# A change to a kernel

A Trainium2 kernel in Tile. Each change is traced through the code before it is run; then its result is given, and at the end why.

## The kernel

This version passes the check below. Parts that the changes do not touch are left out, as marked.

~~~python
import math
from contextlib import ExitStack
import concourse.bass as bass
import concourse.tile as tile
from concourse import mybir
from concourse._compat import with_exitstack
from concourse.masks import make_identity
F32 = mybir.dt.float32
BF16 = mybir.dt.bfloat16
I32 = mybir.dt.int32
U8 = mybir.dt.uint8
AF = mybir.ActivationFunctionType
OP = mybir.AluOpType
PSUM = bass.MemoryType.PSUM
P = 128
NEG0 = -1e9
NEG1 = -1e30
EPS_HEAD = 1e-6
EPS = 1e-5
LOW = 1e-30
HIGH = 1e20
@with_exitstack
def fast_path(
    ctx: ExitStack,
    tc: tile.TileContext,
    x: bass.AP,
    adj: bass.AP,
    w0: bass.AP,
    a_src: bass.AP,
    a_dst: bass.AP,
    bias0: bass.AP,
    lng0: bass.AP,
    lnb0: bass.AP,
    gamma1: bass.AP,
    beta1: bass.AP,
    gamma2: bass.AP,
    beta2: bass.AP,
    w1: bass.AP,
    b1: bass.AP,
    w2: bass.AP,
    b2: bass.AP,
    out: bass.AP,
    ok: bass.AP,
):
    nc = tc.nc
    B, N, D = x.shape
    H0, _, HO = w0.shape
    T = a_src.shape[2]
    DFF = w1.shape[1]
    H1 = 8
    HD = D // H1
    NB = N // P
    DC = D // P
    FC = DFF // P
# ... lines 55 to 102 stand in the diff
        return t
    bias0_r = rows(bias0, "bias0_r")
    lng0_r = rows(lng0, "lng0_r")
    lnb0_r = rows(lnb0, "lnb0_r")
    g1_r = rows(gamma1, "g1_r")
    be1_r = rows(beta1, "be1_r")
    g2_r = rows(gamma2, "g2_r")
    be2_r = rows(beta2, "be2_r")
    b2_r = rows(b2, "b2_r")
    w1_sb = const.tile([P, DC, DFF], F32, name="w1_sb")
    nc.scalar.dma_start(w1_sb, w1.rearrange("(c p) f -> p c f", p=P))
    w2_sb = const.tile([P, FC, D], F32, name="w2_sb")
# ... lines 115 to 131 stand in the diff
        t = two.tile([P, D], F32, name="na")
# ... lines 133 to 264 stand in the diff
            tiles = [ps_s.tile([P, 2, HALF], F32, name="ps") for _ in range(2)]
            for e in range(QUAD):
                q = e * HD
                nc.tensor.matmul(
                    tiles[e // 2][:, e % 2, :],
                    nT[q : q + HD, quad, keys],
                    nT[q : q + HD, quad, cols],
                    start=True,
# ... lines 273 to 282 stand in the diff
        def products(acc, ps, quad, jb):
            for pair in range(2):
                for e in range(2):
                    nc.tensor.matmul(
                        acc[pair][e * VW : (e + 1) * VW, :],
                        v1[:, jb, quad * QUAD + pair * 2 + e, :],
                        ps[pair][:, e, :],
                        start=jb == 0,
# ... lines 291 to 297 stand in the diff
                for jb in range(NB):
                    now = ps
                    if jb + 1 < NB:
                        ps = scores(n, quad, jb + 1)
                    products(acc, now, quad, jb)
                for pair in range(2):
                    nc.vector.tensor_copy(oT[:, quad * 2 + pair, :], acc[pair])
            for q in range(BPH):
                k = n * BPH + q
                pt = ps_t.tile([P, H1 // 2, P], F32, name="pt")
# ... lines 308 to 318 stand in the diff
        nc.vector.tensor_mul(o, av[:, :, 0:HD], rinv[:, :, None].to_broadcast([P, H1, HD]))
        of = o.rearrange("p h e -> p (h e)")
        nc.gpsimd.tensor_add(of, of, x1[:, k, :])
        nc.gpsimd.tensor_add(xs[:, k, :], x1[:, k, :], b2_r)
        nc.gpsimd.tensor_add(xs[:, k, :], xs[:, k, :], of)
        y = two.tile([P, 1, D], F32, name="y")
        norm_affine(y[:, 0, :], of, g2_r, be2_r)
        pt = ps_t.tile([P, BPH, P], F32, name="pt")
# ... lines 327 to 332 stand in the diff
            hid = one.tile([P, FC, HALF], F32, name="big")
            for f in range(FC):
                ph = ps_s.tile([P, HALF], F32, name="ps")
                for c in range(DC):
                    nc.tensor.matmul(
                        ph, w1_sb[:, c, f * P : (f + 1) * P], yT[:, c, cols], start=c == 0, stop=c == DC - 1
                    )
                nc.scalar.activation(hid[:, f, :], ph, AF.Gelu, bias=b1_sb[:, f : f + 1], scale=1.0)
            for q in range(BPH):
                k = n * BPH + q
                po = ps_o.tile([P, D], F32, name="po")
                for f in range(FC):
                    nc.tensor.matmul(
                        po, hid[:, f, q * P : (q + 1) * P], w2_sb[:, f, :], start=f == 0, stop=f == FC - 1
                    )
                z = two.tile([P, D], F32, name="z")
# ... lines 349 to 416 stand in the diff
    tc: tile.TileContext,
    x: bass.AP,
    adj: bass.AP,
    w0: bass.AP,
    a_src: bass.AP,
    a_dst: bass.AP,
    bias0: bass.AP,
    lng0: bass.AP,
    lnb0: bass.AP,
    gamma1: bass.AP,
    beta1: bass.AP,
    gamma2: bass.AP,
    beta2: bass.AP,
    w1: bass.AP,
    b1: bass.AP,
    w2: bass.AP,
    b2: bass.AP,
    out: bass.AP,
):
    nc = tc.nc
    B, N, D = x.shape
    H0, _, HO = w0.shape
    T = a_src.shape[2]
    DFF = w1.shape[1]
    H1 = 8
    HD = D // H1
    NB = N // P
    DC = D // P
    FC = DFF // P
    HALF = 512
    NH = N // HALF
    BPH = HALF // P
    R = H0 * T
    G = 32
    SCALE1 = 1.0 / math.sqrt(HD)
    assert H0 * HO == D and R <= G and DC * P == D and NB * P == N
    const = ctx.enter_context(tc.tile_pool(name="const", bufs=1))
    one = ctx.enter_context(tc.tile_pool(name="one", bufs=1))
    two = ctx.enter_context(tc.tile_pool(name="two", bufs=2))
    three = ctx.enter_context(tc.tile_pool(name="three", bufs=3))
    small = ctx.enter_context(tc.tile_pool(name="small", bufs=4))
    ps_s = ctx.enter_context(tc.tile_pool(name="ps_s", bufs=2, space=PSUM))
    ps_t = ctx.enter_context(tc.tile_pool(name="ps_t", bufs=2, space=PSUM))
    ps_o = ctx.enter_context(tc.tile_pool(name="ps_o", bufs=2, space=PSUM))
    ident = const.tile([P, P], F32, name="ident")
    make_identity(nc, ident)
    sel = const.tile([3 * G, R], BF16, name="sel")
    nc.vector.memset(sel, 0.0)
    for g in range(3):
        nc.vector.tensor_copy(sel[g * G : g * G + R, :], ident[g * G : g * G + R, g * G : g * G + R])
    mhalf = const.tile([P, H0], F32, name="mhalf")
    nc.vector.memset(mhalf, -0.5)
    w0_sb = const.tile([P, DC, H0, HO], F32, name="w0_sb")
    for c in range(DC):
        nc.scalar.dma_start(w0_sb[:, c], w0[:, c * P : (c + 1) * P, :].rearrange("h p e -> p h e"))
    w0f = w0_sb.rearrange("p c h e -> p c (h e)")
    avec = []
    for name, src in (("asrc", a_src), ("adst", a_dst)):
        a = const.tile([P, DC, 3 * G], F32, name=name)
        nc.vector.memset(a, 0.0)
        for h in range(H0):
            c, q = divmod(h * HO, P)
            nc.scalar.dma_start(a[q : q + HO, c, h * T : (h + 1) * T], src[h])
        for g in range(1, 3):
            nc.vector.tensor_copy(a[:, :, g * G : g * G + R], a[:, :, 0:R])
        avec.append(a)
    def rows(src, name):
        t = const.tile([P, D], F32, name=name)
        nc.scalar.dma_start(t, bass.AP(tensor=src.tensor, offset=src.offset, ap=[[0, P], [1, D]]))
        return t
    bias0_r = rows(bias0, "bias0_r")
    lng0_r = rows(lng0, "lng0_r")
    lnb0_r = rows(lnb0, "lnb0_r")
    g1_r = rows(gamma1, "g1_r")
    be1_r = rows(beta1, "be1_r")
    g2_r = rows(gamma2, "g2_r")
    be2_r = rows(beta2, "be2_r")
    b2_r = rows(b2, "b2_r")
    w1_sb = const.tile([P, DC, DFF], F32, name="w1_sb")
    nc.scalar.dma_start(w1_sb, w1.rearrange("(c p) f -> p c f", p=P))
    w2_sb = const.tile([P, FC, D], F32, name="w2_sb")
    nc.scalar.dma_start(w2_sb, w2.rearrange("(c p) d -> p c d", p=P))
    b1_sb = const.tile([P, FC], F32, name="b1_sb")
    nc.scalar.dma_start(b1_sb, b1.rearrange("c p -> p c"))
    def rstd(var, eps, n):
        v = small.tile([P, n], F32, name=f"v{n}")
        nc.vector.tensor_scalar(v, var, eps, None, op0=OP.add)
        r = small.tile([P, n], F32, name=f"r{n}")
        nc.gpsimd.tensor_tensor(r, v, mhalf[:, :n], op=OP.pow)
        return r
    def normalise(dst, src):
        st = small.tile([P, 6], F32, name="st")
        nc.vector.bn_stats(st, src)
        mv = small.tile([P, 2], F32, name="mv")
        nc.vector.bn_aggr(mv, st)
        r = rstd(mv[:, 1:2], EPS, 1)
        nc.vector.tensor_scalar(dst, src, mv[:, 0:1], r, op0=OP.subtract, op1=OP.mult)
    def norm_affine(dst, src, g, b):
        t = two.tile([P, D], F32, name="na")
        normalise(t, src)
        nc.gpsimd.tensor_mul(t, t, g)
        nc.gpsimd.tensor_add(dst, t, b)
    def transpose_rows(dst, src, k):
        pt = ps_t.tile([P, BPH, P], F32, name="pt")
        for c in range(DC):
            nc.tensor.transpose(pt[:, c, :], src[:, k, c * P : (c + 1) * P], ident)
        nc.scalar.copy(dst[:, :, k * P : (k + 1) * P], pt[:, :DC, :])
    def prepare(xb):
        xT = two.tile([P, DC, N], F32, name="fT")
        for k in range(NB):
            transpose_rows(xT, xb, k)
        h = one.tile([P, NB, D], F32, name="h")
        for k in range(NB):
            ph = ps_o.tile([P, D], F32, name="po")
            for c in range(DC):
                nc.tensor.matmul(ph, xT[:, c, k * P : (k + 1) * P], w0f[:, c, :], start=c == 0, stop=c == DC - 1)
            nc.vector.tensor_copy(h[:, k, :], ph)
        hT = one.tile([P, DC, N], F32, name="big")
        for m in range(DC):
            ph = ps_s.tile([P, N], F32, name="ps")
            for n in range(NH):
                cols = slice(n * HALF, (n + 1) * HALF)
                for c in range(DC):
                    nc.tensor.matmul(
                        ph[:, cols], w0f[:, c, m * P : (m + 1) * P], xT[:, c, cols], start=c == 0, stop=c == DC - 1
                    )
            nc.scalar.copy(hT[:, m, :], ph)
        parts = []
        for name, a in zip(("es3", "ed3"), avec):
            pe = ps_s.tile([P, N], F32, name="ps")
            for n in range(NH):
                cols = slice(n * HALF, (n + 1) * HALF)
                for c in range(DC):
                    nc.tensor.matmul(pe[: 3 * G, cols], a[:, c, :], hT[:, c, cols], start=c == 0, stop=c == DC - 1)
            e3 = two.tile([3 * G, N], BF16, name=name)
            rest = one.tile([3 * G, N], F32, name="rest")
            nc.scalar.copy(e3, pe[: 3 * G, :])
            for g in (1, 2):
                s = slice(g * G, (g + 1) * G)
                nc.vector.tensor_sub(rest[s], pe[s, :], e3[s])
                nc.vector.tensor_copy(e3[s], rest[s])
            s = slice(2 * G, 3 * G)
            nc.vector.tensor_sub(rest[s], rest[s], e3[s])
            nc.vector.tensor_copy(e3[s], rest[s])
            parts.append(e3)
        return h, parts[0], parts[1]
    def masks(b, k, neg1):
        ak = two.tile([P, N], I32, name="ak")
        nc.sync.dma_start(ak, adj[b, k * P : (k + 1) * P, :])
        mt = two.tile([P, T, N], U8, name="mt")
        for t in range(T):
            nc.gpsimd.tensor_scalar(mt[:, t, :], ak, float(t + 1), None, op0=OP.is_equal)
        neg0 = two.tile([P, N], F32, name="neg0")
        nc.gpsimd.tensor_scalar(neg0, ak, 0.0, NEG0, op0=OP.is_equal, op1=OP.mult)
        nc.gpsimd.tensor_scalar(neg1[:, k, :], ak, 0.0, NEG1, op0=OP.is_le, op1=OP.mult)
        return mt, neg0
    def logits0(k, hd, es3, ed3, mt, neg0, sums):
        w = two.tile([P, N], F32, name="w")
        for t in range(T):
            yield
            r = hd * T + t
            e = ps_s.tile([P, N], F32, name="ps")
            for n in range(NH):
                cols = slice(n * HALF, (n + 1) * HALF)
                nc.tensor.matmul(
                    e[:, cols], sel[:, r : r + 1].to_broadcast([3 * G, P]), ed3[:, cols], start=True, stop=False
                )
                nc.tensor.matmul(
                    e[:, cols],
                    es3[:, k * P : (k + 1) * P],
                    sel[:, r : r + 1].to_broadcast([3 * G, HALF]),
                    start=False,
                    stop=True,
                )
            if t == 0:
                nc.vector.tensor_mul(w, e, mt[:, t, :])
            else:
                nc.vector.copy_predicated(w, mt[:, t, :], e)
        p = three.tile([P, N], F32, name="p")
        nc.vector.scalar_tensor_tensor(p, w, 0.01, w, op0=OP.mult, op1=OP.max)
        mx = small.tile([P, 1], F32, name="mx")
        nc.vector.tensor_tensor_reduce(p, p, neg0, 1.0, -3e38, OP.add, OP.max, mx)
        nmx = small.tile([P, 1], F32, name="nmx")
        nc.vector.tensor_scalar(nmx, mx, -1.0, None, op0=OP.mult)
        nc.scalar.activation(p, p, AF.Exp, bias=nmx, scale=1.0, accum_out=sums[:, hd : hd + 1])
        return p
    def after0(k, av, sums, xb, h, x1, nrm):
        rinv = small.tile([P, H0], F32, name="rinv0")
        nc.vector.reciprocal(rinv, sums)
        o = two.tile([P, H0, HO], F32, name="o")
        nc.vector.tensor_mul(o, av, rinv[:, :, None].to_broadcast([P, H0, HO]))
        of = o.rearrange("p h e -> p (h e)")
        nc.gpsimd.tensor_add(of, of, bias0_r)
        nc.vector.scalar_tensor_tensor(of, of, 0.0, h[:, k, :], op0=OP.max, op1=OP.add)
        mv = small.tile([P, H0, 2], F32, name="mv0")
        for hd in range(H0):
            st = small.tile([P, 6], F32, name="st")
            nc.vector.bn_stats(st, o[:, hd, :])
            nc.vector.bn_aggr(mv[:, hd, :], st)
        r = rstd(mv[:, :, 1], EPS_HEAD, H0)
        nc.vector.tensor_sub(o, o, mv[:, :, 0:1].to_broadcast([P, H0, HO]))
        nc.vector.tensor_mul(o, o, r[:, :, None].to_broadcast([P, H0, HO]))
        nc.gpsimd.tensor_mul(of, of, lng0_r)
        nc.gpsimd.tensor_add(of, of, lnb0_r)
        nc.gpsimd.tensor_add(of, of, xb[:, k, :])
        normalise(x1[:, k, :], of)
        norm_affine(nrm[:, k, :], x1[:, k, :], g1_r, be1_r)
    def logits1(k, hd, nT, neg1, sums, mxs):
        c, q = divmod(hd * HD, P)
        s = ps_s.tile([P, N], F32, name="ps")
        for n in range(NH):
            cols = slice(n * HALF, (n + 1) * HALF)
# ... lines 629 to 632 left out
        mx = mxs[:, hd : hd + 1]
        nc.vector.tensor_tensor_reduce(p, s, neg1[:, k, :], SCALE1, -3e38, OP.add, OP.max, mx)
        nmx = small.tile([P, 1], F32, name="nmx")
        nc.vector.tensor_scalar(nmx, mx, -1.0, None, op0=OP.mult)
        nc.scalar.activation(p, p, AF.Exp, bias=nmx, scale=1.0, accum_out=sums[:, hd : hd + 1])
        return p
    def after1(k, av, sums, mxs, x1, xs, yT):
        edge = small.tile([P, H1], F32, name="edge")
        nc.vector.tensor_scalar(edge, mxs, NEG1 / 10, None, op0=OP.is_gt)
        rinv = small.tile([P, H1], F32, name="rinv1")
# ... lines 643 to 648 left out
        of = o.rearrange("p h e -> p (h e)")
# ... lines 650 to 654 left out
        pt = ps_t.tile([P, BPH, P], F32, name="pt")
# ... lines 656 to 661 left out
            hid = one.tile([P, FC, HALF], F32, name="big")
            for f in range(FC):
                ph = ps_s.tile([P, HALF], F32, name="ps")
# ... lines 665 to 671 left out
                po = ps_o.tile([P, D], F32, name="po")
# ... lines 673 to 680 left out
    def attention(nheads, width, front, values, after):
        todo = [(k, hd) for k in range(NB) for hd in range(nheads)]
        acc, weights, turned = {}, {}, {}
        def products(k, hd):
            if hd == 0:
                acc[k] = ps_o.tile([P, nheads, width], F32, name="po")
            pT = turned.pop((k, hd))
            for j in range(NB):
                nc.tensor.matmul(
                    acc[k][:, hd, :],
                    pT[:, j, :],
                    values[:, j, hd * width : (hd + 1) * width],
                    start=j == 0,
                    stop=j == NB - 1,
                )
                if j % BPH == BPH - 1:
                    yield
            if hd == nheads - 1:
                after(k, acc.pop(k))
        def turn(k, hd):
            p = weights.pop((k, hd))
            pT = turned[k, hd] = three.tile([P, NB, P], F32, name="pT")
            for g in range(NH):
                pt = ps_t.tile([P, BPH, P], F32, name="pt")
                for q in range(BPH):
                    j = g * BPH + q
                    nc.tensor.transpose(pt[:, q, :], p[:, j * P : (j + 1) * P], ident)
                nc.scalar.copy(pT[:, g * BPH : (g + 1) * BPH, :], pt)
                yield
        def logits(k, hd):
            weights[k, hd] = yield from front(k, hd)
        stages = (logits, turn, products)
        for i in range(len(todo) + len(stages) - 1):
            running = [f(*todo[i - s]) for s, f in enumerate(stages) if 0 <= i - s < len(todo)]
            while running:
                running = [r for r in running if next(r, running) is not running]
    with tc.For_i(0, B) as b:
        xb = two.tile([P, NB, D], F32, name="xb")
        nc.sync.dma_start(xb, x[b].rearrange("(k p) d -> p k d", p=P))
        h, es3, ed3 = prepare(xb)
        neg1 = one.tile([P, NB, N], BF16, name="neg1")
        x1 = one.tile([P, NB, D], F32, name="x1")
        nrm = one.tile([P, NB, D], F32, name="nrm")
        nT = two.tile([P, DC, N], F32, name="fT")
        sums, mxs, extra = {}, {}, {}
        def front0(k, hd):
            if hd == 0:
                extra[k] = masks(b, k, neg1)
                sums[k] = small.tile([P, H0], F32, name="sums0")
            return (yield from logits0(k, hd, es3, ed3, *extra[k], sums[k]))
        def done0(k, av):
            after0(k, av, sums.pop(k), xb, h, x1, nrm)
            transpose_rows(nT, nrm, k)
        attention(H0, HO, front0, h, done0)
        xs = one.tile([P, NB, D], F32, name="xs")
        yT = two.tile([P, DC, N], F32, name="fT")
# ... lines 737 to 747 left out
def tile_two_graph_layers(ctx: ExitStack, tc: tile.TileContext, *args: bass.AP):
    nc = tc.nc
    pool = ctx.enter_context(tc.tile_pool(name="outcome", bufs=1))
    ok = pool.tile([P, 1], F32, name="ok")
    fast_path(tc, *args, ok)
    verdict = pool.tile([1, 1], I32, name="verdict")
    with tc.tile_pool(name="ps_v", bufs=1, space=PSUM) as ps_v, tc.tile_pool(name="sb_v", bufs=1) as sb_v:
        ident = sb_v.tile([P, P], F32, name="ident_v")
# ... lines 756 to 758 left out
        least = sb_v.tile([1, 1], F32, name="least")
        nc.vector.tensor_reduce(least, row, axis=mybir.AxisListType.X, op=OP.min)
# ... lines 761 to 771 left out
def kernel(**inputs):
# ... lines 773 to 783 left out
    for name in _INS:
        a = _np.ascontiguousarray(laid[name])
        arrays[f"in_{name}_dram"] = a
        args.append(nc.dram_tensor(f"in_{name}_dram", a.shape, _mybir.dt.from_np(a.dtype), kind="ExternalInput").ap())
    shape = tuple(laid["x"].shape)
    args.append(nc.dram_tensor("out_0_dram", shape, F32, kind="ExternalOutput").ap())
# ... lines 790 to 793 left out
~~~

## The check

Each version is built for the chip and then run in the instruction-level simulator with its race detector on. The run must end, and the outputs must be finite and agree with the reference within bounds. A version can fail by a data race, a semaphore race, a deadlock, NaN or inf, wrong values, a read of memory that it has not written, or a refusal by the build. The simulator fills memory that was never written with NaN and refuses most reads of bytes that still belong to an earlier tile. Tile gives a tile its slot at its first write; tiles of one tag take their slots in the order in which the code first writes them, while other ready work may be reordered; a deadlock over slots is found when the kernel is built.

## Change 1, to the kernel above

~~~diff
--- before.py
+++ after.py
@@ -55,48 +55,58 @@
     HALF = 512
     NH = N // HALF
     BPH = HALF // P
-    R = H0 * T
-    G = 32
+    Q = 32
+    PAIR = 2
+    GB = 2
     VW = 64
     SCALE1 = 1.0 / math.sqrt(HD)
-    assert H0 * HO == D and R <= G and DC * P == D and NB * P == N
+    assert H0 * HO == D and PAIR * HO == P and H0 * Q == P and DC * P == D and NB * P == N
     const = ctx.enter_context(tc.tile_pool(name="const", bufs=1))
     one = ctx.enter_context(tc.tile_pool(name="one", bufs=1))
     two = ctx.enter_context(tc.tile_pool(name="two", bufs=2))
     three = ctx.enter_context(tc.tile_pool(name="three", bufs=3))
+    five = ctx.enter_context(tc.tile_pool(name="five", bufs=5))
     small = ctx.enter_context(tc.tile_pool(name="small", bufs=4))
     ps_s = ctx.enter_context(tc.tile_pool(name="ps_s", bufs=2, space=PSUM))
     ps_t = ctx.enter_context(tc.tile_pool(name="ps_t", bufs=2, space=PSUM))
     ps_o = ctx.enter_context(tc.tile_pool(name="ps_o", bufs=2, space=PSUM))
     ident = const.tile([P, P], F32, name="ident")
     make_identity(nc, ident)
-    sel = const.tile([3 * G, R], BF16, name="sel")
-    nc.vector.memset(sel, 0.0)
-    for g in range(3):
-        nc.vector.tensor_copy(sel[g * G : g * G + R, :], ident[g * G : g * G + R, g * G : g * G + R])
     identb = const.tile([P, P], BF16, name="identb")
     nc.vector.tensor_copy(identb, ident)
+    minus = const.tile([P, P], BF16, name="minus")
+    nc.vector.tensor_scalar(minus, ident, -1.0, None, op0=OP.mult)
+    far = const.tile([P, 1], F32, name="far")
+    nc.vector.memset(far, -NEG1)
+    spread = const.tile([P, P], F32, name="spread")
+    nc.vector.memset(spread, 0.0)
+    for h in range(H0):
+        nc.vector.memset(spread[h * Q : h * Q + 1, :], 1.0)
     v1 = const.tile([P, NB, H1, VW], F32, name="v1")
     nc.vector.memset(v1, 0.0)
     nc.vector.memset(v1[:, :, :, HD : HD + 1], 1.0)
-    okr = const.tile([P, NB * H1], F32, name="okr")
+    mhalf = const.tile([P, GB * H0], F32, name="mhalf")
+    nc.vector.memset(mhalf, -0.5)
+    NR = NB * (H1 + 2 * H0)
+    okr = const.tile([P, NR], F32, name="okr")
     nc.vector.memset(okr, 1.0)
-    mhalf = const.tile([P, H0], F32, name="mhalf")
-    nc.vector.memset(mhalf, -0.5)
-    w0_sb = const.tile([P, DC, H0, HO], F32, name="w0_sb")
+    types = const.tile([P, B * NB], F32, name="types")
+    w0e = const.tile([P, DC, D + H0], F32, name="w0e")
     for c in range(DC):
-        nc.scalar.dma_start(w0_sb[:, c], w0[:, c * P : (c + 1) * P, :].rearrange("h p e -> p h e"))
-    w0f = w0_sb.rearrange("p c h e -> p c (h e)")
-    avec = []
-    for name, src in (("asrc", a_src), ("adst", a_dst)):
-        a = const.tile([P, DC, 3 * G], F32, name=name)
-        nc.vector.memset(a, 0.0)
         for h in range(H0):
-            c, q = divmod(h * HO, P)
-            nc.scalar.dma_start(a[q : q + HO, c, h * T : (h + 1) * T], src[h])
-        for g in range(1, 3):
-            nc.vector.tensor_copy(a[:, :, g * G : g * G + R], a[:, :, 0:R])
-        avec.append(a)
+            nc.scalar.dma_start(w0e[:, c, h * HO : (h + 1) * HO], w0[h, c * P : (c + 1) * P, :])
+    wsrc = const.tile([P, DC, P], F32, name="wsrc")
+    nc.vector.memset(wsrc, 0.0)
+    for src, dst in ((a_src, wsrc.rearrange("p c (h q) -> p c h q", q=Q)[:, :, :, 0]), (a_dst, w0e[:, :, D : D + H0])):
+        a = one.tile([P, H0, HO, T], F32, name="big")
+        nc.scalar.dma_start(
+            a.rearrange("p h e t -> p (h e t)"),
+            bass.AP(tensor=src.tensor, offset=src.offset, ap=[[0, P], [1, H0 * HO * T]]),
+        )
+        for c in range(DC):
+            t = two.tile([P, H0, HO], F32, name="nrm")
+            nc.vector.tensor_mul(t, w0e[:, c, 0:D].rearrange("p (h e) -> p h e", e=HO), a[:, :, :, 0])
+            nc.vector.tensor_reduce(dst[:, c, :], t, axis=mybir.AxisListType.X, op=OP.add)
     def rows(src, name):
         t = const.tile([P, D], F32, name=name)
         nc.scalar.dma_start(t, bass.AP(tensor=src.tensor, offset=src.offset, ap=[[0, P], [1, D]]))
@@ -115,17 +125,21 @@
     nc.scalar.dma_start(w2_sb, w2.rearrange("(c p) d -> p c d", p=P))
     b1_sb = const.tile([P, FC], F32, name="b1_sb")
     nc.scalar.dma_start(b1_sb, b1.rearrange("c p -> p c"))
+    def power(src, n, name):
+        r = small.tile([P, n], F32, name=name)
+        nc.gpsimd.tensor_tensor(r, src, mhalf[:, :n], op=OP.pow)
+        return r
     def rstd(var, eps, n):
         v = small.tile([P, n], F32, name=f"v{n}")
         nc.vector.tensor_scalar(v, var, eps, None, op0=OP.add)
-        r = small.tile([P, n], F32, name=f"r{n}")
-        nc.gpsimd.tensor_tensor(r, v, mhalf[:, :n], op=OP.pow)
-        return r
-    def normalise(dst, src):
+        return power(v, n, f"r{n}")
+    def statistics(src, mv):
         st = small.tile([P, 6], F32, name="st")
         nc.vector.bn_stats(st, src)
+        nc.vector.bn_aggr(mv, st)
+    def normalise(dst, src):
         mv = small.tile([P, 2], F32, name="mv")
-        nc.vector.bn_aggr(mv, st)
+        statistics(src, mv)
         r = rstd(mv[:, 1:2], EPS, 1)
         nc.vector.tensor_scalar(dst, src, mv[:, 0:1], r, op0=OP.subtract, op1=OP.mult)
     def norm_affine(dst, src, g, b):
@@ -133,132 +147,186 @@
         normalise(t, src)
         nc.gpsimd.tensor_mul(t, t, g)
         nc.gpsimd.tensor_add(dst, t, b)
-    def transpose_rows(dst, srcs, k):
-        pt = ps_t.tile([P, BPH, P], F32, name="pt")
-        for c in range(DC):
-            nc.tensor.transpose(pt[:, c, :], srcs[c], ident)
-        nc.scalar.copy(dst[:, :, k * P : (k + 1) * P], pt[:, :DC, :])
+    def transpose_rows(dst, src, k):
+        pt = ps_t.tile([P, DC, GB, P], F32, name="pt")
+        for g in range(GB):
+            for c in range(DC):
+                nc.tensor.transpose(pt[:, c, g, :], src[:, g, c * P : (c + 1) * P], ident)
+        nc.scalar.copy(dst[:, :, k * P : (k + GB) * P], pt.rearrange("p c g q -> p c (g q)"))
     xbs = {}
     def load_x(b):
         xbs[b] = one.tile([P, NB, D], F32, name="xb")
         nc.sync.dma_start(xbs[b], x[b].rearrange("(k p) d -> p k d", p=P))
-    def prepare(xb):
-        xT = two.tile([P, DC, N], F32, name="fT")
-        for k in range(NB):
-            transpose_rows(xT, [xb[:, k, c * P : (c + 1) * P] for c in range(DC)], k)
-        h = one.tile([P, NB, D], F32, name="h")
-        for k in range(NB):
-            ph = ps_o.tile([P, D], F32, name="po")
-            for c in range(DC):
-                nc.tensor.matmul(ph, xT[:, c, k * P : (k + 1) * P], w0f[:, c, :], start=c == 0, stop=c == DC - 1)
-            nc.vector.tensor_copy(h[:, k, :], ph)
-        hT = one.tile([P, DC, N], F32, name="big")
-        for m in range(DC):
-            ph = ps_s.tile([P, N], F32, name="ps")
-            for n in range(NH):
-                cols = slice(n * HALF, (n + 1) * HALF)
-                for c in range(DC):
-                    nc.tensor.matmul(
-                        ph[:, cols], w0f[:, c, m * P : (m + 1) * P], xT[:, c, cols], start=c == 0, stop=c == DC - 1
-                    )
-            nc.scalar.copy(hT[:, m, :], ph)
-        parts = []
-        for name, a in zip(("es3", "ed3"), avec):
-            pe = ps_s.tile([P, N], F32, name="ps")
-            for n in range(NH):
-                cols = slice(n * HALF, (n + 1) * HALF)
-                for c in range(DC):
-                    nc.tensor.matmul(pe[: 3 * G, cols], a[:, c, :], hT[:, c, cols], start=c == 0, stop=c == DC - 1)
-            e3 = one.tile([3 * G, N], BF16, name=name)
-            rest = two.tile([P, N], F32, name="w")[: 3 * G]
-            nc.scalar.copy(e3, pe[: 3 * G, :])
-            for g in (1, 2):
-                s = slice(g * G, (g + 1) * G)
-                nc.vector.tensor_sub(rest[s], pe[s, :], e3[s])
-                nc.vector.tensor_copy(e3[s], rest[s])
-            s = slice(2 * G, 3 * G)
-            nc.vector.tensor_sub(rest[s], rest[s], e3[s])
-            nc.vector.tensor_copy(e3[s], rest[s])
-            parts.append(e3)
-        return h, parts[0], parts[1]
     adj_blocks = {}
     def load_adj(i):
         b, k = divmod(i, NB)
         if b < B:
-            ak = adj_blocks[i] = two.tile([P, N], I32, name="ak")
-            nc.sync.dma_start(ak, adj[b, k * P : (k + 1) * P, :])
-    def masks(b, k, neg1):
-        ak = adj_blocks.pop(b * NB + k)
-        mt = two.tile([P, T, N], U8, name="mt")
-        for t in range(T):
-            nc.gpsimd.tensor_scalar(mt[:, t, :], ak, float(t + 1), None, op0=OP.is_equal)
-        neg0 = two.tile([P, N], F32, name="neg0")
-        nc.gpsimd.tensor_scalar(neg0, ak, 0.0, NEG0, op0=OP.is_equal, op1=OP.mult)
-        edge = two.tile([P, N], BF16, name="edge")
-        nc.gpsimd.tensor_scalar(edge, ak, 0.0, None, op0=OP.is_gt)
-        pt = ps_t.tile([P, NB, P], BF16, name="pt")
-        for j in range(NB):
-            nc.tensor.transpose(pt[:, j, :], edge[:, j * P : (j + 1) * P], identb)
-        nc.scalar.activation(neg1[:, :, k * P : (k + 1) * P], pt, AF.Copy, bias=NEG1, scale=-NEG1)
-        load_adj(b * NB + k + 2)
-        return mt, neg0
-    def logits0(k, hd, es3, ed3, mt, neg0, sums):
-        w = two.tile([P, N], F32, name="w")
-        for t in range(T):
-            yield
-            r = hd * T + t
-            e = ps_s.tile([P, N], F32, name="ps")
+            ak = adj_blocks[i] = three.tile([P, N], BF16, name="ak")
+            nc.gpsimd.dma_start(ak, adj[b, k * P : (k + 1) * P, :])
+    def prepare(xb, factors):
+        xT = one.tile([P, DC, N], F32, name="fT")
+        for k in range(0, NB, GB):
+            transpose_rows(xT, xb[:, k : k + GB, :], k)
+        es = ps_s.tile([P, NH, HALF], F32, name="ps")
+        for n in range(NH):
+            for c in range(DC):
+                nc.tensor.matmul(
+                    es[:, n, :], wsrc[:, c, :], xT[:, c, n * HALF : (n + 1) * HALF], start=c == 0, stop=c == DC - 1
+                )
+        esr = one.tile([P, NH, HALF], F32, name="x1")
+        nc.scalar.copy(esr, es)
+        h = one.tile([P, NB, D + H0], F32, name="h")
+        for k in range(NB):
+            ph = ps_o.tile([P, D + H0], F32, name="po")
+            for c in range(DC):
+                nc.tensor.matmul(ph, xT[:, c, k * P : (k + 1) * P], w0e[:, c, :], start=c == 0, stop=c == DC - 1)
+            nc.vector.tensor_copy(h[:, k, :], ph)
+        cb = one.tile([P, H0, N], F32, name="big")
+        for pair in range(H0 // PAIR):
+            pbs = [ps_s.tile([P, NH, HALF], F32, name="ps") for _ in range(PAIR)]
             for n in range(NH):
-                cols = slice(n * HALF, (n + 1) * HALF)
-                nc.tensor.matmul(
-                    e[:, cols], sel[:, r : r + 1].to_broadcast([3 * G, P]), ed3[:, cols], start=True, stop=False
+                for e in range(PAIR):
+                    q = slice((pair * PAIR + e) * Q, (pair * PAIR + e + 1) * Q)
+                    nc.tensor.matmul(pbs[e][:, n, :], spread[q, :], esr[q, n, :], start=True, stop=True)
+            for e in range(PAIR):
+                nc.scalar.activation(
+                    cb[:, pair * PAIR + e, :], pbs[e].rearrange("p n q -> p (n q)"), AF.Exp, scale=0.99
                 )
-                nc.tensor.matmul(
-                    e[:, cols],
-                    es3[:, k * P : (k + 1) * P],
-                    sel[:, r : r + 1].to_broadcast([3 * G, HALF]),
-                    start=False,
-                    stop=True,
-                )
-            if t == 0:
-                nc.vector.tensor_mul(w, e, mt[:, t, :])
-            else:
-                nc.vector.copy_predicated(w, mt[:, t, :], e)
-        p = three.tile([P, N], F32, name="p")
-        nc.vector.scalar_tensor_tensor(p, w, 0.01, w, op0=OP.mult, op1=OP.max)
-        mx = small.tile([P, 1], F32, name="mx")
-        nc.vector.tensor_tensor_reduce(p, p, neg0, 1.0, -3e38, OP.add, OP.max, mx)
-        nmx = small.tile([P, 1], F32, name="nmx")
-        nc.vector.tensor_scalar(nmx, mx, -1.0, None, op0=OP.mult)
-        nc.scalar.activation(p, p, AF.Exp, bias=nmx, scale=1.0, accum_out=sums[:, hd : hd + 1])
-        return p
-    def after0(k, av, sums, xb, h, x1):
-        rinv = small.tile([P, H0], F32, name="rinv0")
-        nc.vector.reciprocal(rinv, sums)
-        o = two.tile([P, H0, HO], F32, name="o")
-        nc.vector.tensor_mul(o, av, rinv[:, :, None].to_broadcast([P, H0, HO]))
-        of = o.rearrange("p h e -> p (h e)")
-        nc.gpsimd.tensor_add(of, of, bias0_r)
-        nc.vector.scalar_tensor_tensor(of, of, 0.0, h[:, k, :], op0=OP.max, op1=OP.add)
-        mv = small.tile([P, H0, 2], F32, name="mv0")
-        for hd in range(H0):
-            st = small.tile([P, 6], F32, name="st")
-            nc.vector.bn_stats(st, o[:, hd, :])
-            nc.vector.bn_aggr(mv[:, hd, :], st)
-        r = rstd(mv[:, :, 1], EPS_HEAD, H0)
-        nc.vector.tensor_sub(o, o, mv[:, :, 0:1].to_broadcast([P, H0, HO]))
-        nc.vector.tensor_mul(o, o, r[:, :, None].to_broadcast([P, H0, HO]))
-        nc.gpsimd.tensor_mul(of, of, lng0_r)
-        nc.gpsimd.tensor_add(of, of, lnb0_r)
-        nc.gpsimd.tensor_add(of, of, xb[:, k, :])
-        normalise(x1[:, k, :], of)
-        nrm = two.tile([P, D], F32, name="nrm")
-        norm_affine(nrm, x1[:, k, :], g1_r, be1_r)
-        nc.gpsimd.tensor_copy(v1[:, k, :, 0:HD], nrm.rearrange("p (h e) -> p h e", e=HD))
-        return nrm
-    def attention1(nT, negm, x1, xs, yT):
+        ed = h[:, :, D : D + H0]
+        nc.scalar.activation(factors, ed, AF.Exp)
+        dinv = one.tile([P, NB, H0], F32, name="dinv")
+        nc.scalar.activation(dinv, ed, AF.Exp, scale=-0.99)
+        v0 = one.tile([P, NB, H0, HO], F32, name="v0")
+        for k in range(NB):
+            nc.gpsimd.tensor_mul(
+                v0[:, k],
+                h[:, k, 0:D].rearrange("p (h e) -> p h e", e=HO),
+                factors[:, k, :, None].to_broadcast([P, H0, HO]),
+            )
+        for k in range(NB):
+            nc.gpsimd.tensor_add(xb[:, k, :], xb[:, k, :], lnb0_r)
+        return h, v0, cb, dinv
+    def masks(b):
+        mask = one.tile([P, NB, N], BF16, name="mask")
+        gap = one.tile([P, NB, N], BF16, name="gap")
+        for k in range(NB):
+            i = b * NB + k
+            ak = adj_blocks.pop(i)
+            pt = ps_t.tile([P, NB, P], BF16, name="pt")
+            for j in range(NB):
+                nc.tensor.transpose(pt[:, j, :], ak[:, j * P : (j + 1) * P], identb)
+            nc.vector.tensor_copy(mask[:, :, k * P : (k + 1) * P], pt)
+            nc.scalar.activation(gap[:, :, k * P : (k + 1) * P], pt, AF.Relu, bias=far, scale=NEG1)
+            nc.scalar.activation(ak, ak, AF.Square, bias=mhalf[:, 0:1], accum_out=types[:, i : i + 1])
+            load_adj(i + 3)
+        return mask, gap
+    def attention0(v0, cb, dinv, factors, mask, rinv, after):
+        for n in range(NH):
+            cols = slice(n * HALF, (n + 1) * HALF)
+            oT = two.tile([P, H0 // PAIR, HALF], F32, name="oT0")
+            for pair in range(H0 // PAIR):
+                acc = ps_s.tile([P, 2, HALF], F32, name="ps")
+                for j2 in range(0, NB, 2):
+                    ps = {}
+                    for jb in (j2, j2 + 1):
+                        p = ps[jb] = five.tile([P, PAIR, HALF], F32, name="p")
+                        for e in range(PAIR):
+                            hd = pair * PAIR + e
+                            nc.vector.scalar_tensor_tensor(
+                                p[:, e, :],
+                                cb[:, hd, cols],
+                                dinv[:, jb, hd : hd + 1],
+                                mask[:, jb, cols],
+                                op0=OP.max,
+                                op1=OP.mult,
+                            )
+                        for e in range(PAIR):
+                            for q in range(HO // Q):
+                                at = e * HO + q * Q
+                                nc.tensor.matmul(
+                                    acc[at : at + Q, 0, :],
+                                    v0[:, jb, pair * PAIR + e, q * Q : (q + 1) * Q],
+                                    ps[jb][:, e, :],
+                                    start=jb == 0,
+                                    stop=jb == NB - 1,
+                                )
+                    for e in range(PAIR):
+                        for jb in (j2, j2 + 1):
+                            at = e * HO + (jb - j2) * Q
+                            nc.tensor.matmul(
+                                acc[at : at + Q, 1, :],
+                                factors[:, jb, pair * PAIR + e : pair * PAIR + e + 1].to_broadcast([P, Q]),
+                                ps[jb][:, e, :],
+                                start=j2 == 0,
+                                stop=j2 == NB - 2,
+                            )
+                nc.scalar.copy(oT[:, pair, :], acc[:, 0, :])
+                sT = two.tile([P, HALF], F32, name="sT")
+                nc.vector.tensor_copy(sT, acc[:, 1, :])
+                pt = ps_t.tile([P, BPH, P], F32, name="pt")
+                for q in range(BPH):
+                    nc.tensor.transpose(pt[:, q, :], sT[:, q * P : (q + 1) * P], ident)
+                parts = pt.rearrange("p k (e i z) -> p k e i z", e=PAIR, z=Q)
+                sums = small.tile([P, BPH, PAIR], F32, name="sums")
+                nc.vector.tensor_copy(sums, parts[:, :, :, 0, 0])
+                nc.vector.tensor_add(sums, sums, parts[:, :, :, 1, 0])
+                nc.vector.reciprocal(rinv[:, n * BPH : (n + 1) * BPH, pair * PAIR : (pair + 1) * PAIR], sums)
+            for q in range(0, BPH, GB):
+                pt = ps_t.tile([P, GB, D], F32, name="pt")
+                for g in range(GB):
+                    for pair in range(H0 // PAIR):
+                        nc.tensor.transpose(
+                            pt[:, g, pair * P : (pair + 1) * P], oT[:, pair, (q + g) * P : (q + g + 1) * P], ident
+                        )
+                after(n * BPH + q, pt)
+    def after0(k, pt, rinv, xl, h, x1, nT):
+        blocks = slice(k, k + GB)
+        heads = [P, GB * H0, HO]
+        o = two.tile([P, GB, D], F32, name="o0")
+        oh = o.rearrange("p g (h e) -> p (g h) e", e=HO)
+        nc.vector.tensor_mul(
+            oh,
+            pt.rearrange("p g (h e) -> p (g h) e", e=HO),
+            rinv[:, blocks, :].rearrange("p g h -> p (g h)")[:, :, None].to_broadcast(heads),
+        )
+        nc.gpsimd.tensor_add(o, o, bias0_r[:, None, :].to_broadcast([P, GB, D]))
+        nc.vector.scalar_tensor_tensor(o, o, 0.0, h[:, blocks, 0:D], op0=OP.max, op1=OP.add)
+        s = small.tile([P, GB * H0], F32, name="s0")
+        nc.vector.tensor_reduce(s, oh, axis=mybir.AxisListType.X, op=OP.add)
+        nc.vector.scalar_tensor_tensor(
+            oh, s[:, :, None].to_broadcast(heads), -1.0 / HO, oh, op0=OP.mult, op1=OP.add
+        )
+        sq = two.tile([P, GB, D], F32, name="sq")
+        nc.scalar.activation(sq, o, AF.Square)
+        v = small.tile([P, GB * H0], F32, name="v0s")
+        nc.vector.tensor_reduce(v, sq.rearrange("p g (h e) -> p (g h) e", e=HO), axis=mybir.AxisListType.X, op=OP.add)
+        nc.vector.tensor_scalar(v, v, 1.0 / HO, EPS_HEAD, op0=OP.mult, op1=OP.add)
+        r = power(v, GB * H0, "r0")
+        nc.vector.tensor_mul(oh, oh, r[:, :, None].to_broadcast(heads))
+        nc.gpsimd.tensor_mul(o, o, lng0_r[:, None, :].to_broadcast([P, GB, D]))
+        nc.vector.tensor_add(o, o, xl[:, blocks, :])
+        mv = small.tile([P, GB, 2], F32, name="mv0")
+        for g in range(GB):
+            statistics(o[:, g, :], mv[:, g, :])
+        r = rstd(mv[:, :, 1], EPS, GB)
+        u = small.tile([P, GB], F32, name="u")
+        nc.vector.tensor_mul(u, r, r)
+        nc.vector.tensor_mul(u, u, mv[:, :, 1])
+        r1 = rstd(u, EPS, GB)
+        nrm = two.tile([P, GB, D], F32, name="nrm")
+        for g in range(GB):
+            nc.vector.tensor_scalar(
+                x1[:, k + g, :], o[:, g, :], mv[:, g, 0:1], r[:, g : g + 1], op0=OP.subtract, op1=OP.mult
+            )
+            nc.vector.scalar_tensor_tensor(
+                nrm[:, g, :], x1[:, k + g, :], r1[:, g : g + 1], g1_r, op0=OP.mult, op1=OP.mult
+            )
+        nc.gpsimd.tensor_add(nrm, nrm, be1_r[:, None, :].to_broadcast([P, GB, D]))
+        for g in range(GB):
+            nc.gpsimd.tensor_copy(v1[:, k + g, :, 0:HD], nrm[:, g, :].rearrange("p (h e) -> p h e", e=HD))
+        transpose_rows(nT, nrm, k)
+    def attention1(nT, gap, x1, xs, yT, rinv):
         QUAD = 4
-        rinv = one.tile([P, NB, H1], F32, name="rinv1")
         def scores(n, quad, jb):
             cols = slice(n * HALF, (n + 1) * HALF)
             keys = slice(jb * P, (jb + 1) * P)
@@ -273,10 +341,10 @@
                     stop=False,
                 )
             for e in range(QUAD):
-                nc.tensor.matmul(tiles[e // 2][:, e % 2, :], identb, negm[:, jb, cols], start=False, stop=True)
+                nc.tensor.matmul(tiles[e // 2][:, e % 2, :], minus, gap[:, jb, cols], start=False, stop=True)
             ps = []
             for t in tiles:
-                p = three.tile([P, 2, HALF], F32, name="p")
+                p = five.tile([P, 2, HALF], F32, name="p")
                 nc.scalar.activation(p, t, AF.Exp, scale=SCALE1)
                 ps.append(p)
             return ps
@@ -291,7 +359,7 @@
                         stop=jb == NB - 1,
                     )
         for n in range(NH):
-            oT = one.tile([P, H1 // 2, HALF], F32, name="oT")
+            oT = one.tile([P, H1 // 2, HALF], F32, name="v0")
             for quad in range(H1 // QUAD):
                 acc = [ps_o.tile([P, HALF], F32, name="po") for _ in range(2)]
                 ps = scores(n, quad, 0)
@@ -308,11 +376,6 @@
                 for pair in range(H1 // 2):
                     nc.tensor.transpose(pt[:, pair, :], oT[:, pair, q * P : (q + 1) * P], ident)
                 after1(k, pt.rearrange("p a (e v) -> p (a e) v", v=VW), rinv[:, k, :], x1, xs, yT)
-        rf = rinv.rearrange("p k h -> p (k h)")
-        for op, bound in ((OP.max, LOW), (OP.min, HIGH)):
-            seen = small.tile([P, NB * H1], F32, name="seen")
-            nc.vector.scalar_tensor_tensor(seen, rf, bound, rf, op0=op, op1=OP.is_equal)
-            nc.vector.tensor_tensor(okr, okr, seen, op=OP.min)
     def after1(k, av, rinv, x1, xs, yT):
         nc.vector.reciprocal(rinv, av[:, :, HD])
         o = two.tile([P, H1, HD], F32, name="o")
@@ -327,6 +390,11 @@
         for c in range(DC):
             nc.tensor.transpose(pt[:, c, :], y[:, 0, c * P : (c + 1) * P], ident)
         nc.scalar.copy(yT[:, :, k * P : (k + 1) * P], pt[:, :DC, :])
+    def in_range(values):
+        for op, bound in ((OP.max, LOW), (OP.min, HIGH)):
+            seen = small.tile([P, NR], F32, name="seen")
+            nc.vector.scalar_tensor_tensor(seen, values, bound, values, op0=op, op1=OP.is_equal)
+            nc.vector.tensor_tensor(okr, okr, seen, op=OP.min)
     def mlp(b, yT, xs):
         for n in range(NH):
             cols = slice(n * HALF, (n + 1) * HALF)
@@ -349,68 +417,33 @@
                 nc.vector.tensor_add(z, po, xs[:, k, :])
                 normalise(z, z)
                 nc.sync.dma_start(out[b, k * P : (k + 1) * P, :], z)
-    def attention(nheads, width, front, values, after):
-        todo = [(k, hd) for k in range(NB) for hd in range(nheads)]
-        acc, weights, turned = {}, {}, {}
-        def products(k, hd):
-            if hd == 0:
-                acc[k] = ps_o.tile([P, nheads, width], F32, name="po")
-            pT = turned.pop((k, hd))
-            for j in range(NB):
-                nc.tensor.matmul(
-                    acc[k][:, hd, :],
-                    pT[:, j, :],
-                    values[:, j, hd * width : (hd + 1) * width],
-                    start=j == 0,
-                    stop=j == NB - 1,
-                )
-                if j % BPH == BPH - 1:
-                    yield
-            if hd == nheads - 1:
-                after(k, acc.pop(k))
-        def turn(k, hd):
-            p = weights.pop((k, hd))
-            pT = turned[k, hd] = two.tile([P, NB, P], F32, name="pT")
-            for g in range(NH):
-                pt = ps_t.tile([P, BPH, P], F32, name="pt")
-                for q in range(BPH):
-                    j = g * BPH + q
-                    nc.tensor.transpose(pt[:, q, :], p[:, j * P : (j + 1) * P], ident)
-                nc.scalar.copy(pT[:, g * BPH : (g + 1) * BPH, :], pt)
-                yield
-        def logits(k, hd):
-            weights[k, hd] = yield from front(k, hd)
-        stages = (logits, turn, products)
-        for i in range(len(todo) + len(stages) - 1):
-            running = [f(*todo[i - s]) for s, f in enumerate(stages) if 0 <= i - s < len(todo)]
-            while running:
-                running = [r for r in running if next(r, running) is not running]
     load_x(0)
-    load_adj(0)
-    load_adj(1)
+    for i in range(3):
+        load_adj(i)
     for b in range(B):
         xb = xbs.pop(b)
-        h, es3, ed3 = prepare(xb)
+        seen = two.tile([P, NR], F32, name="ranges")
+        rinv1 = seen[:, 0 : NB * H1].rearrange("p (k h) -> p k h", h=H1)
+        rinv0 = seen[:, NB * H1 : NB * (H1 + H0)].rearrange("p (k h) -> p k h", h=H0)
+        factors = seen[:, NB * (H1 + H0) : NR].rearrange("p (k h) -> p k h", h=H0)
+        h, v0, cb, dinv = prepare(xb, factors)
+        mask, gap = masks(b)
+        x1 = one.tile([P, NB, D], F32, name="x1")
+        nT = one.tile([P, DC, N], F32, name="nT")
+        attention0(v0, cb, dinv, factors, mask, rinv0, lambda k, pt: after0(k, pt, rinv0, xb, h, x1, nT))
         if b + 1 < B:
             load_x(b + 1)
-        neg1 = one.tile([P, NB, N], BF16, name="neg1")
-        x1 = one.tile([P, NB, D], F32, name="x1")
-        nT = two.tile([P, DC, N], F32, name="fT")
-        sums, extra = {}, {}
-        def front0(k, hd):
-            if hd == 0:
-                extra[k] = masks(b, k, neg1)
-                sums[k] = small.tile([P, H0], F32, name="sums0")
-            return (yield from logits0(k, hd, es3, ed3, *extra[k], sums[k]))
-        def done0(k, av):
-            nrm = after0(k, av, sums.pop(k), xb, h, x1)
-            transpose_rows(nT, [nrm[:, c * P : (c + 1) * P] for c in range(DC)], k)
-        attention(H0, HO, front0, h, done0)
-        xs = one.tile([P, NB, D], F32, name="xs")
-        yT = two.tile([P, DC, N], F32, name="fT")
-        attention1(nT, neg1, x1, xs, yT)
+        xs = one.tile([P, NB, D], F32, name="h")
+        yT = one.tile([P, DC, N], F32, name="fT")
+        attention1(nT, gap, x1, xs, yT, rinv1)
+        in_range(seen)
         mlp(b, yT, xs)
-    nc.vector.tensor_reduce(ok, okr, axis=mybir.AxisListType.X, op=OP.min)
+    right = const.tile([P, B * NB], F32, name="right")
+    nc.vector.tensor_scalar(right, types, N / 4, None, op0=OP.is_equal)
+    nc.vector.tensor_reduce(ok, right, axis=mybir.AxisListType.X, op=OP.min)
+    least = const.tile([P, 1], F32, name="least_r")
+    nc.vector.tensor_reduce(least, okr, axis=mybir.AxisListType.X, op=OP.min)
+    nc.vector.tensor_tensor(ok, ok, least, op=OP.min)
 @with_exitstack
 def general_path(
     ctx: ExitStack,
~~~

### Trace

1. Hunks in order.
- Constants: `Q=32, PAIR=2, GB=2`; new pool `five`; `minus`, `far`, `spread`, `types`, `w0e [P,DC,D+H0]`, `wsrc`; `okr` widens to `NR`; setup tiles under tags `big` and `nrm`.
- Helpers: `power`, `statistics`.
- `transpose_rows` takes two blocks; `ak` becomes BF16 through a GpSimd DMA, pool `three`; `prepare`, `masks`, `attention0`, `after0` rewritten; tags `fT`, `x1`, `h`, `big`, `v0`, `mask`, `gap`, `ps`, `pt`.
- `scores`: `minus`×`gap`; `p` moves to `five`.
- `oT` of `attention1` takes tag `v0`.
- The range check moves to `in_range`.
- Main loop: `seen`, `xs` on tag `h`, `yT` on `fT`, `load_x` moved, new `ok`.

2. Shapes. `H0*Q == P` gives H0=4; `PAIR*HO == P` gives HO=64; D=256, DC=2, HD=32. N is not printed; `ps` of [P,N] fp32 with bufs=2 beside `pt` and `po` fits 8 banks at N=1024, so NB=8, NH=2, BPH=4, NR=128. T, B and DFF are not printed. The assert holds if the passing shapes are these: `QUAD*HD`=128 agrees with HD=32.

3. PSUM. `ps` [P,2,512] fp32 is 2 banks ×2 = 4. `pt`: [2,2,128] fp32, [8,128] bf16, [2,256] fp32 are all 2 KiB, ×2 = 2 banks. `po` [P,260] fp32 is 1040 B, ×2 = 2 banks. Total 8.

4. SBUF per partition, KiB.
- Pool `one`: `xb` 8; `fT` 8; `nT` 8; `x1` 8 (`esr` 4); `h` 8×260×4 = 8320 B, 8.125; `big` = max(`cb` 16, `hid` 2·FC, `a` T); `v0` 8; `mask` 16; `gap` 16; `dinv` 0.125. With DFF=1024, `hid` is 16: sum 96.25.
- Pool `two`: `nrm` 2, `oT0` 4, `sT` 2, `o0` 2, `sq` 2, `na`, `o`, `y`, `z` 1 each, `ranges` 0.5: 16.5 ×2 = 33.
- `three`: `ak` 2×3 = 6. `five`: 4×5 = 20. `small`: `seen` 0.5×4 plus small tags, about 4.
- `const`: `v1` 16, rows 8, `w1_sb` and `w2_sb` 8 each at DFF=1024, `w0e` 2.03, `wsrc` 1, the rest about 3.1: about 46.2.
Total about 205 at DFF=1024, near the ≈208 KiB usable stated in the Trainium skill, "SBUF — State Buffer". At DFF=512 it falls to 197. A byte sum cannot be formed without DFF; the margin is slim but positive in both cases.

5. Does a shared tag deadlock? `x1`: `esr` is last read by the `spread` matmuls, before `x1` is written in `after0`. `h`: the last read is `after0(6)`; `xs` is first written in `after1`. `fT`: `xT` ends in `prepare`, `yT` ends in `mlp`. `v0`: last read in `attention0`, then two `oT`. `big`: `a`, `a`, `cb`, `hid`, `hid`, next `cb`. `xb`: `load_x(b+1)` follows `attention0`, the last reader. Stores of `out[b]` on the sync queue come behind that load, and the load depends on nothing after it. `ak`: `load_adj(i+3)` is traced after the Square on `ak` i. Blocks 8–10 hold three slots until `masks(1)`, and no other tile has that tag. `p` needs two live tiles in `attention0` and four in `attention1`, against five slots. `pbs` takes both `ps` slots after `es` is copied out. No cycle forms.

6. Partition starts. `spread[h*Q : h*Q+1]` memsets start at 0, 32, 64, 96. The `spread[q]`, `esr[q]` operands start together at 0/32/64/96. The two row tiles write `pbs[0]` and `pbs[1]`, separate tiles. Pair 1 reuses the slots only after the Exp has read them. `esr` rows other than h·32 are 0, since `wsrc` is memset and `es` writes all 128 partitions.

7. Accumulation in `acc`. Bank 0: `at` = 0, 32, 64, 96, one group per quadrant, `start=jb==0`, `stop` at jb=7. Bank 1: `at = e*64 + (jb-j2)*32`, again four quadrants, started at j2=0, stopped at j2=6. The Trainium skill, "PSUM — Partial Sum Buffer", says the zero region is bank × written quadrants, so no start clears another group. All are K=128, no row tiles. `parts[...,0,0] + parts[...,1,0]` reads columns e·64 and e·64+32: even and odd key blocks. The add has one PSUM input only, because `sums` is in SBUF.

8. Arithmetic of layer 0. For LeakyReLU 0.01, exp(lrelu(a+b)) = e^{0.01a}·e^{b}·max(e^{0.99a}, e^{-0.99b}). Here `cb` = e^{0.99a} varies along `cols`, `dinv` = e^{-0.99b} and `factors` = e^{b} along partitions of block `jb`; e^{0.01a} cancels per row. Which vector goes with the row? In the old `logits0`, `es3[:, k*P:...]` is the stationary operand, so src varies by output row and dst by key. Now `wsrc` feeds `cb` (query columns) and `a_dst` feeds `w0e[:, :, D:]` (keys). These agree. `mask[:, j, k*P:]` holds adj transposed, key on partitions.

9. Edge types. Only `a[..., 0]` is used and `mask` is the raw adj value. With adj=2 or more the fast result is wrong. `types` sums (ak−0.5)²: 0.25 for 0 or 1, so N/4 = 256 exactly only when every entry is 0 or 1, with fp32 accumulation. The output written back to `ak` is bf16, where 0.25 is exact. Otherwise `right` is 0 and `ok` is 0. The lines that branch on `verdict` to `general_path` are left out. An empty row gives a sum of 0 and an infinite `rinv0`; `in_range` then clears `okr`, but inf would have appeared on the way. The data are not printed; the old `rinv1` had the same exposure only in layer 1, under the same adjacency.

10. `gap` = Relu(−1e30·ak + 1e30): 1e30 at 0, and at 1 a fused exact 0, as `far` and the scale are the same fp32 value. `minus`×`gap` adds −1e30, giving exp 0.

11. `after0`. Per-head mean and variance are by hand over HO=64. `lnb0_r` is pre-added to `xb` after the transposes that read it; Tile orders that write after them, and `h` comes from `xT`. The second norm uses mean 0 and variance r²·var, which is `u`. `mhalf` is 8 wide; n = 8, 2, 1 fit. `oT[:, pair]` rows are e·64+column, so `pt[:, g, pair*128:]` is head order.

12. First writes. `seen`: `factors` in `prepare`, `rinv0` for n∈{0,1}, q-blocks 0–3, pairs 0–1, `rinv1` for k=0..7, all before `in_range`. `w0e[:, :, 256:260]` is written by the reduce before `prepare` reads it. `types` gets each column once, i=0..B·NB−1, via `accum_out`. `nT` is filled by k=0,2,4,6.

13. Legality. The int32→bf16 cast is on the GpSimd queue, which the Trainium skill, "DMA: Bandwidth & Descriptors", names as the only one that casts. GpSimd operands are all SBUF. `bias=far` is a [P,1] pointer on Relu, not Copy. The bf16 `pt` is read by VectorE and ScalarE, which Tile serializes per bank. One open point: `accum_out` with a bf16 output in the Square could meet a builder precision check; the accumulator tile itself is fp32.

14. Weighing. No fault is certain from the printed lines. Possible ones, in order met: SBUF space (step 4) or a builder check (step 13), then inf on the way for unusual data (step 9). The riskiest new access is the eight interleaved groups in `acc`, closed by `at = e * HO + q * Q` and `at = e * HO + (jb - j2) * Q`, one quadrant each. The forecast is a pass.

Verdict before the run: it passes the check (chance of passing: 62 in 100).

### Result

The version passed the check. It also gave the right result on a Trainium2 chip.

## Why change 1 passed

A near version was refused by the build:

~~~text
ValueError: Not enough space for pool "two" with 43 kb per partition, max_allocated=0 in MemoryType.SB. There was 25.65625 kb per partition left
  Pool allocated at kernel.py:66
  line 815, in kernel: tile_two_graph_layers(tc, *args)
~~~

From that version to this one (the hunks that bear on the fault; 7 others are left out):

~~~diff
--- before.py
+++ after.py
@@ -66,5 +66,5 @@
     two = ctx.enter_context(tc.tile_pool(name="two", bufs=2))
     three = ctx.enter_context(tc.tile_pool(name="three", bufs=3))
-    eight = ctx.enter_context(tc.tile_pool(name="eight", bufs=8))
+    five = ctx.enter_context(tc.tile_pool(name="five", bufs=5))
     small = ctx.enter_context(tc.tile_pool(name="small", bufs=4))
     ps_s = ctx.enter_context(tc.tile_pool(name="ps_s", bufs=2, space=PSUM))
@@ -95,5 +99,5 @@
     nc.vector.memset(wsrc, 0.0)
     for src, dst in ((a_src, wsrc.rearrange("p c (h q) -> p c h q", q=Q)[:, :, :, 0]), (a_dst, w0e[:, :, D : D + H0])):
-        a = two.tile([P, H0, HO, T], F32, name="w")
+        a = one.tile([P, H0, HO, T], F32, name="big")
         nc.scalar.dma_start(
             a.rearrange("p h e t -> p (h e t)"),
@@ -161,5 +165,5 @@
             nc.gpsimd.dma_start(ak, adj[b, k * P : (k + 1) * P, :])
     def prepare(xb, factors):
-        xT = one.tile([P, DC, N], F32, name="xT")
+        xT = one.tile([P, DC, N], F32, name="fT")
         for k in range(0, NB, GB):
             transpose_rows(xT, xb[:, k : k + GB, :], k)
@@ -170,5 +174,5 @@
                     es[:, n, :], wsrc[:, c, :], xT[:, c, n * HALF : (n + 1) * HALF], start=c == 0, stop=c == DC - 1
                 )
-        esr = two.tile([P, NH, HALF], F32, name="w")
+        esr = one.tile([P, NH, HALF], F32, name="x1")
         nc.scalar.copy(esr, es)
         h = one.tile([P, NB, D + H0], F32, name="h")
@@ -178,5 +182,5 @@
                 nc.tensor.matmul(ph, xT[:, c, k * P : (k + 1) * P], w0e[:, c, :], start=c == 0, stop=c == DC - 1)
             nc.vector.tensor_copy(h[:, k, :], ph)
-        cb = one.tile([P, H0, N], F32, name="cb")
+        cb = one.tile([P, H0, N], F32, name="big")
         for pair in range(H0 // PAIR):
             pbs = [ps_s.tile([P, NH, HALF], F32, name="ps") for _ in range(PAIR)]
@@ -226,9 +230,14 @@
                     ps = {}
                     for jb in (j2, j2 + 1):
+                        p = ps[jb] = five.tile([P, PAIR, HALF], F32, name="p")
                         for e in range(PAIR):
                             hd = pair * PAIR + e
-                            p = ps[jb, e] = eight.tile([P, HALF], F32, name="p0")
                             nc.vector.scalar_tensor_tensor(
-                                p, cb[:, hd, cols], dinv[:, jb, hd : hd + 1], mask[:, jb, cols], op0=OP.max, op1=OP.mult
+                                p[:, e, :],
+                                cb[:, hd, cols],
+                                dinv[:, jb, hd : hd + 1],
+                                mask[:, jb, cols],
+                                op0=OP.max,
+                                op1=OP.mult,
                             )
                         for e in range(PAIR):
@@ -333,8 +342,8 @@
                 )
             for e in range(QUAD):
-                nc.tensor.matmul(tiles[e // 2][:, e % 2, :], identb, negm[:, jb, cols], start=False, stop=True)
+                nc.tensor.matmul(tiles[e // 2][:, e % 2, :], minus, gap[:, jb, cols], start=False, stop=True)
             ps = []
             for t in tiles:
-                p = three.tile([P, 2, HALF], F32, name="p")
+                p = five.tile([P, 2, HALF], F32, name="p")
                 nc.scalar.activation(p, t, AF.Exp, scale=SCALE1)
                 ps.append(p)
@@ -351,5 +360,5 @@
                     )
         for n in range(NH):
-            oT = one.tile([P, H1 // 2, HALF], F32, name="oT")
+            oT = one.tile([P, H1 // 2, HALF], F32, name="v0")
             for quad in range(H1 // QUAD):
                 acc = [ps_o.tile([P, HALF], F32, name="po") for _ in range(2)]
@@ -425,7 +434,7 @@
         if b + 1 < B:
             load_x(b + 1)
-        xs = one.tile([P, NB, D], F32, name="xs")
-        yT = one.tile([P, DC, N], F32, name="yT")
-        attention1(nT, negm, x1, xs, yT, rinv1)
+        xs = one.tile([P, NB, D], F32, name="h")
+        yT = one.tile([P, DC, N], F32, name="fT")
+        attention1(nT, gap, x1, xs, yT, rinv1)
         in_range(seen)
         mlp(b, yT, xs)
~~~

The weak place is SBUF space: every tag costs its largest tile times `bufs`, and the build refuses a pool that exceeds the remainder. The message shows the refusal: pool `two` wanted 43 kb, with 25.65625 kb left after `const` and `one`.

The printed tags of `two` add to 16.5 KiB. The near version also had tag `w` for `a` and `esr`; 43/2 − 16.5 = 5 KiB, likely `a` at T=5. Moving `a` to `name="big"` and `esr` to `name="x1"` leaves 33.

Pool `one` shrinks by sharing tags. `xT` and `yT` on `fT`, `xs` on `h` and `oT` on `v0` save 8 KiB each. `cb` on `big` beside `hid` saves 16 at DFF=1024 (inferred). That is 40, so 25.66 + 40, about 65.7 KiB, remain, before whatever the left-out hunks change in `const` and `one`.

`five` (5×4 = 20) replaces `eight` (8×2 = 16) and `p` in `three` (3×4 = 12). The need is 33 + 6 + 20 + about 3.5 for `small` = 62.5, a margin near 3 KiB. Keeping `w` or the old `p` pools would exceed the remainder (computed, not run).

The sharing is safe because lifetimes do not overlap: `esr` is last read in `prepare`, `h` in the last `after0`, and `v0` in `attention0`, each before the next tile of its tag is written.

The trace in hindsight. Steps 4 and 5 decided it: 96.25 + 33 + 6 + 20 + 4 + 46.2 = about 205.5 KiB, and no cycle over the shared tags. The message's 43 kb agrees with the 16.5 count plus `w` if `w` is 5 KiB; T is not printed. Step 14 named `acc` as the riskiest access, while the near run shows space, which it ranked first among open faults.

Steps 2 and 4 rested on inferred N and unprinted DFF; step 9 rested on the left-out branch on `verdict`. The result settles the space doubt and the `accum_out` doubt of step 13. It does not show whether `general_path` produced the output.

To carry over. When a rewrite adds large SBUF tiles, sum each pool as largest tile per tag times `bufs` against the usable partition size. For every tag that is then shared in a `bufs=1` pool, confirm that the earlier tile's last read precedes the next tile's first write.
